# A change to a kernel

A Trainium2 kernel in raw Bass. Each change is traced through the code before it is run; then its result is given, and at the end why.

## The inputs

From the reference program:

~~~python
kernel_name = 'mk_metaformer_d1_conv_nhwc768_r4_23c597'
~~~

The reference program's inputs, by name, type and shape:

~~~text
x: float32 [2, 48, 48, 192]
L0_conv_registers: float32 [16, 192]
L0_conv_qkv_w: float32 [576, 192]
L0_conv_qkv_b: float32 [576]
L0_conv_out_w: float32 [192, 192]
L0_conv_out_b: float32 [192]
L0_ffn_gate_w: float32 [16, 192]
L0_ffn_w1: float32 [16, 512, 192]
L0_ffn_w2: float32 [16, 192, 512]
L0_ffn_w3: float32 [16, 512, 192]
L0_ffn_sw1: float32 [1024, 192]
L0_ffn_sw2: float32 [192, 1024]
L0_ffn_sw3: float32 [1024, 192]
~~~

## The kernel

This version passes the check below. Parts that the changes do not touch are left out, as marked.

~~~python
import itertools
import concourse.bass as bass
from concourse import mybir
from contextlib import ExitStack
def metaformer_block(nc, x, kv_reg_t, wqk, bqk, wv, bv, wo, bo, gate_t, w13a, w13b, w2, sw13, sw2,
                     ident, tri, mask_q, mask_k, token_ids, iota_e, iota_s, list_init, out):
    f32, bf16, i32 = mybir.dt.float32, mybir.dt.bfloat16, mybir.dt.int32
    ALU, ACT, AX = mybir.AluOpType, mybir.ActivationFunctionType, mybir.AxisListType
    ds = bass.ds
    D, SIDE, NB = 192, 48, 12
    BAND = 8 * SIDE
    T = NB * BAND
    NT = T // 128
    QR, QC, HALO = 8, 16, 3
    KR, KC = QR + 2 * HALO, QC + 2 * HALO
    NREG, H, E = 16, 12, 16
    NKEY = KR * KC
    CH = 110
    KW = 3 * CH
    PADT = HALO * SIDE
    KC0 = [min(max(QC * c - HALO, 0), SIDE - KC) for c in range(3)]
    HD = 16
    WR = QR * KC
    Q_PART, K_PART = (0, 0, 0, 1, 1, 2), (0, 1, 2, 0, 1, 0)
    EX, INTER = 16, 512
    SINTER = 1024
    SLOTS = 2 * T // 128 + EX
    V8, AHEAD = 8, 7
    USED = (2 * T - EX) // 128 + EX
    STEPS = -(-USED // V8)
    XW = 256
    ctx = ExitStack()
    with ctx:
        def sem(name):
            return ctx.enter_context(nc.semaphore(name))
        def sems(name, n):
            return [sem(f"{name}{i}") for i in range(n)]
        q_dram = nc.dram_tensor("q_dram", (3, 2, 96, NT, 128), bf16).ap()
        k_dram = nc.dram_tensor("k_dram", (3, 2, 96, 3, (T // SIDE + 2 * HALO) * KC), bf16).ap()
        kreg_dram = nc.dram_tensor("kreg_dram", (3, 2, 96, NREG), bf16).ap()
        v_dram = nc.dram_tensor("v_dram", (T + 2 * PADT, D), f32).ap()
        xn_dram = nc.dram_tensor("xn_dram", (T + 128, XW), f32).ap()
        xt_dram = nc.dram_tensor("xt_dram", (D, T), f32).ap()
        acc_dram = nc.dram_tensor("acc_dram", (T + 128, D), f32).ap()
        list_dram = nc.dram_tensor("list_dram", (128 * SLOTS, 2), i32).ap()
        top = nc.sbuf_usable_end // 64 * 64 - 128
        cursor = [(nc.sbuf_base + 63) // 64 * 64]
        def place(name, shape, dt, at=None):
            size = 2 if dt == bf16 else 4
            for n in shape[1:]:
                size *= n
            size = (size + 31) // 32 * 32
            where = cursor[0] if at is None else at[0]
            t = nc.alloc_sbuf_tensor_at(name, shape, dt, offset=where)
            if at is None:
                cursor[0] += size
            else:
                at[0] += size
            return t
        wqk_sb = place("wqk_sb", [96, 2, 4, 96], f32)
        bqk_sb = place("bqk_sb", [96, 4], f32)
# ... lines 62 to 78 left out
        at = [arena]
        ksp = place("ksp", [120, 3, H, KW], bf16, at)
        qsp = place("qsp", [120, 3, H, 128], bf16, at)
        a_qf = place("a_qf", [96, 2, 2, BAND], f32, at)
        a_kf = place("a_kf", [96, 2, 2, BAND], f32, at)
        a_qr = place("a_qr", [96, 2, 2, 3, 128], f32, at)
        a_kr = place("a_kr", [96, 2, 3, 2, WR], f32, at)
# ... lines 86 to 92 left out
        at = [arena]
        w13a_sb = place("w13a_sb", [128, EX, 2, INTER], f32, at)
        w13b_sb = place("w13b_sb", [128, EX, INTER], f32, at)
        s_h = place("s_h", [128, 8, BAND], f32, at)
        s_sg = place("s_sg", [128, 2, BAND], f32, at)
        stage = at[0]
        assert qk_end <= stage
        at = [stage]
# ... lines 101 to 104 left out
        sums = place("sums", [128, 3, H], f32, at)
# ... lines 106 to 120 left out
        a_xn = place("a_xn", [128, 2, 3, D], f32, at)
        a_xnT = place("a_xnT", [96, 2, 2, BAND], f32, at)
        a_v = place("a_v", [128, 2, 3, D], f32, at)
        a_st = place("a_st", [128, 3, 6], f32, at)
# ... lines 125 to 131 left out
        at = [stage]
        w2_sb = place("w2_sb", [128, EX, 4, D], f32, at)
        after_w2 = at[0]
        at = [stage]
# ... lines 136 to 150 left out
        slot_f = place("slot_f", [128, SLOTS], f32, at)
        assert at[0] <= after_w2
        at = [after_w2]
        c_x2 = place("c_x2", [128, 3, D], f32, at)
        at = [max(b_end, at[0])]
        sw13a_sb = place("sw13a_sb", [128, 2, SINTER], f32, at)
        sw13b_sb = place("sw13b_sb", [128, SINTER], f32, at)
        sw2_sb = place("sw2_sb", [128, 8, D], f32, at)
        c_x = place("c_x", [128, 2, 2, BAND], f32, at)
        assert at[0] <= top, at[0]
        at = [max(b_end, after_w2)]
        xg = place("xg", [128, V8, XW], f32, at)
        xa = place("xa", [128, 2, 128], f32, at)
        xb1 = place("xb1", [128, 2, 128], f32, at)
        xb3 = place("xb3", [128, 2, 128], f32, at)
        m_sg = place("m_sg", [128, 2, INTER], f32, at)
        m_h = place("m_h", [128, 2, INTER], f32, at)
        m_hT = place("m_hT", [128, 2, INTER], f32, at)
        ys = place("ys", [128, V8, D], f32, at)
        assert at[0] <= nc.sbuf_usable_end
        ps = ctx.enter_context(nc.psum_tensor("ps", [128, 8, 512], f32))
        s_const = sem("s_const")
        s_zero = sem("s_zero")
        s_pad = sem("s_pad")
        r_ps = sem("r_ps")
        r_k = sem("r_k")
        r_kst = sem("r_kst")
        s_bq = sem("s_bq")
        s_ksp = sem("s_ksp")
        r_v = sem("r_v")
        r_vin = sem("r_vin")
        s_kpad = sem("s_kpad")
        a_xld = sems("a_xld", 2)
        a_var = sem("a_var")
        a_pow = sem("a_pow")
        b_var = sem("b_var")
        b_pow = sem("b_pow")
        s_half = sem("s_half")
        s_oz = sem("s_oz")
        a_norm = sem("a_norm")
        a_xTps = sem("a_xTps")
        a_xnTev = sem("a_xnTev")
        a_qps = sems("a_qps", 2)
        a_qev = sems("a_qev", 2)
        a_kps = sems("a_kps", 2)
        a_kev = sems("a_kev", 2)
        a_q1, a_q2, a_q3, a_qres = (sem(f"a_{n}") for n in ("q1", "q2", "q3", "qres"))
        a_k1, a_k2, a_k3, a_kres = (sem(f"a_{n}") for n in ("k1", "k2", "k3", "kres"))
        a_st1 = sems("a_st1", 2)
        a_st23 = sems("a_st23", 2)
        a_vps = sems("a_vps", 2)
        a_vev = sems("a_vev", 2)
        a_vst = sems("a_vst", 2)
        dve_s = sem("dve_s")
        b_qld = sems("b_qld", 3)
        b_kld = sems("b_kld", 3)
        b_xld = sems("b_xld", 3)
        b_xb = sem("b_xb")
        b_vld = sems("b_vld", 3)
        b_S = sems("b_S", 2)
        b_O = sems("b_O", 2)
        b_nm = sem("b_nm")
        b_exp = sems("b_exp", 2)
        b_T = sems("b_T", 2)
        b_TevD = sem("b_TevD")
        b_TevA = sem("b_TevA")
        b_rsum = sem("b_rsum")
        b_R = sem("b_R")
        b_oraw = sem("b_oraw")
        b_oTev = sem("b_oTev")
        b_Pps = sem("b_Pps")
        b_x2 = sem("b_x2")
        b_xn2 = sem("b_xn2")
        b_xTevD = sem("b_xTevD")
        b_xTevA = sem("b_xTevA")
        b_lg = sem("b_lg")
        b_x2st = sems("b_x2st", 3)
        b_xn2st = sems("b_xn2st", 3)
        b_xTst = sems("b_xTst", 3)
        r_sub = sem("r_sub")
        r_exp = sem("r_exp")
        r_m = sem("r_m")
        r_tot = sem("r_tot")
        r_totc = sem("r_totc")
        r_rank = sem("r_rank")
        r_done = sem("r_done")
        l_init = sem("l_init")
        l_cp = sem("l_cp")
        l_sc = sems("l_sc", 2)
        l_back = sem("l_back")
        c_w = sem("c_w")
        c_xld = sems("c_xld", 2)
        c_x2ld = sem("c_x2ld")
        c_a = sem("c_a")
        c_b = sem("c_b")
        c_silu = sem("c_silu")
        c_h = sem("c_h")
        c_zps = sem("c_zps")
        c_z = sem("c_z")
        c_acc = sem("c_acc")
        d_w = sem("d_w")
        d_half = sem("d_half")
        d_g = sems("d_g", V8)
        d_xTps = sems("d_xTps", 2)
        d_xTev = sems("d_xTev", 2)
        d_a = sems("d_a", 2)
        d_b = sems("d_b", 2)
        d_silu = sems("d_silu", 2)
        d_h = sems("d_h", 2)
        d_hTps = sems("d_hTps", 2)
        d_hTev = sem("d_hTev")
        d_yps = sems("d_yps", 2)
        d_y = sem("d_y")
        d_sc = sem("d_sc")
        s_out = sem("s_out")
        passed_pool = sem("passed_pool")
        passed_dve = sem("passed_dve")
        pair_stage = place("pair_stage", [128, 2, 2, 2], i32, [top])
        idx_stage = place("idx_stage", [128, 2, 2], i32, [top + 64])
        def patch(dram, i, c, w):
            return dram[ds(i * BAND, BAND), :].rearrange("(r c) d -> r c d", c=SIDE)[
                :, QC * c:QC * (c + 1), 0:w]
        def head(p, hh):
            h = 2 * p + hh
            return h // 4, 32 * (h % 4)
        def back(i, c):
            return (i, c - 1) if c else (i - 1, 2)
        def back2(i, c):
            return (i, 0) if c == 2 else (i - 1, c + 1)
        def pair_back(i, c, p, k):
            if p >= k:
                return i, c, p - k
            return None if type(i) is int and i + c == 0 else (*back(i, c), p - k + 6)
        def tails(i, c):
            return min(3 * i + c, 2) if type(i) is int else 2
        def turns(eng, n, body, last=None, apart=1):
            for j in range(apart):
                body(j)
            with eng.Fori(apart, n - 1 if last else n) as j:
                body(j)
            if last:
                last(n - 1)
        def upto(n):
            return max(n + 1, 0) if type(n) is int else n + 1
        def one_back(u, j):
            return 1 - u, j + u - 1
        def windows(a):
            rows = a.rearrange("p g (r c) -> p (g r) c", c=SIDE)
            return [rows[:, :, KC0[c]:KC0[c] + KC] for c in range(3)]
        block = ctx.enter_context(nc.Block())
        @block.sync
        def _(sp):
            for dst, src in ((wqk_sb, wqk), (bqk_sb, bqk), (wv_sb, wv), (bv_sb, bv), (wo_sb, wo), (bo_sb, bo),
                             (gate_sb, gate_t), (ident_sb, ident), (tri_sb, tri.bitcast(bf16)),
                             (ids_sb, token_ids), (iotae_sb, iota_e), (iotas_sb, iota_s), (reg_t, kv_reg_t)):
                sp.dma_start(dst[:], src).then_inc(s_const, 16)
            sp.dma_start(list_dram.rearrange("(p s) w -> p (s w)", p=128), list_init).then_inc(l_init, 16)
            def load_band(n, u, j):
                sp.wait_ge(a_norm, upto(n - 2))
                sp.dma_start(a_x[:, u, :, :], x[ds(n * BAND, BAND), :].rearrange(
                    "(s p) d -> p s d", p=128)).then_inc(a_xld[u], 16)
            def store_parts(n, u, parts, stored):
                for s in parts:
                    sp.wait_ge((a_q1, a_q2, a_q3)[s], n + 1)
                    sp.dma_start(q_dram[s, :, :, ds(3 * n, 3), :].rearrange("g p c x -> p g (c x)"),
                                 a_qs[:, u, s, :, :, :].rearrange("p g c x -> p g (c x)")).then_inc(stored[u], 16)
                    sp.wait_ge((a_k1, a_k2, a_k3)[s], n + 1)
                    for g in range(2):
                        sp.dma_start(k_dram[s, g, :, :, ds(WR * n + HALO * KC, WR)],
                                     a_ks[:, u, s, :, g, :]).then_inc(stored[u], 16)
            sp.dma_start(qsp[96:120, :, :, :].rearrange("p c h x -> p (c h) x"),
                         mask_q.bitcast(bf16).unsqueeze(1).broadcast_to([24, 3 * H, 128])).then_inc(s_ksp, 16)
            load_band(0, 0, 0)
            load_band(1, 1, 0)
            sp.wait_ge(r_k, 1)
            sp.dma_start(kreg_dram.rearrange("s g p x -> p (s g) x"),
                         reg_ks[:, :, :, :].rearrange("p s g x -> p (s g) x")).then_inc(r_kst, 16)
            sp.wait_ge(r_kst, 16)
            for c in range(3):
                for b in range(6):
                    sp.dma_start(ksp[HD * b:HD * (b + 1), c, :, NKEY:NKEY + NREG],
                                 kreg_dram[K_PART[b]].rearrange("g (h d) x -> d (g h) x", d=HD)
                                 ).then_inc(s_ksp, 16)
            def store_1(n, u):
                store_parts(n, u, (0,), a_st1)
            def store_23(n, u):
                store_parts(n, u, (1, 2), a_st23)
            def bands(j):
                for u in range(2):
                    load_band(2 * j + u, u, j)
                    store_23(2 * j + u - 4, u)
                    store_1(2 * j + u - 2, u)
# ... lines 343 to 365 left out
            def tile_in(i, c):
# ... lines 367 to 375 left out
                sp.wait_ge(b_O[1], 3 * upto(3 * i + c - 3))
                keys = v_dram[ds(i * BAND, KR * SIDE), :].rearrange("(r c) d -> r c d", c=SIDE)
                for k in range(3):
                    rows = min(5, KR - 5 * k)
                    sp.dma_start(vst[0:rows * KC, c, k, :],
                                 keys[5 * k:5 * k + rows, KC0[c]:KC0[c] + KC, :]).then_inc(b_vld[c], 16)
            def tile_out(i, c):
                m = 3 * i + c
                sp.wait_ge(b_x2, m + 1)
                sp.dma_start(patch(acc_dram, i, c, D), x2[:, c, :]).then_inc(b_x2st[c], 16)
                sp.wait_ge(b_xn2, 2 * m + 2)
                sp.dma_start(patch(xn_dram, i, c, XW), xn2[:, c, :]).then_inc(b_xn2st[c], 16)
                sp.wait_ge(b_xTevD, m + 1)
                sp.wait_ge(b_xTevA, m + 1)
                sp.dma_start(xt_dram.rearrange("(k p) t -> p k t", k=2)[:, :, ds(m * 128, 128)],
                             xn2T[:, c, :, :]).then_inc(b_xTst[c], 16)
# ... lines 392 to 410 left out
            sp.wait_ge(b_S[0], 1)
            sp.dma_start(sw13a_sb[0:96, :, :], sw13[:, 0, :, :]).then_inc(c_w, 16)
            sp.dma_start(sw13a_sb[96:128, :, :], sw13[0:32, 1, :, :]).then_inc(c_w, 16)
            for k in range(2):
                sp.dma_start(sw13b_sb[64 * k:64 * (k + 1), :], sw13[32:96, 1, k, :]).then_inc(c_w, 16)
            sp.dma_start(sw2_sb[:], sw2).then_inc(c_w, 16)
            with sp.Fori(1, NB) as i:
# ... lines 418 to 427 left out
            def load_x(n):
                tokens = ds(n * BAND, BAND)
                sp.dma_start(c_x[:, n % 2, 0, :], xt_dram[0:128, tokens]).then_inc(c_xld[n % 2], 16)
                for k in range(2):
                    sp.dma_start(c_x[64 * k:64 * (k + 1), n % 2, 1, :],
                                 xt_dram[128:192, tokens]).then_inc(c_xld[n % 2], 16)
            NW = 2 * (NB - EX // 2)
# ... lines 435 to 459 left out
        def _(pool):
# ... lines 461 to 465 left out
            def load_q(i, c, blocks=range(6)):
                pool.wait_ge(b_S[1], 3 * upto(3 * i + c - 3))
                for b in blocks:
                    pool.dma_start(qsp[HD * b:HD * (b + 1), c, :, :],
                                   q_dram[Q_PART[b], :, :, ds(3 * i + c, 1), :].rearrange(
                                       "g (h d) n x -> d (g h) (n x)", d=HD)).then_inc(b_qld[c], 16)
            def store_v(j, tile=None, last=False):
                for u in range(2):
                    if not (last and u):
                        root_a(2 * j + u + 1)
                    if type(j) is not int or j or u:
                        second_q(*one_back(u, j))
                    pool.wait_ge(a_vev[0], 3 * j + 2 + u)
                    pool.wait_ge(a_vev[1], 3 * j + 1 + 2 * u)
                    pool.dma_start(v_dram[ds(PADT + (2 * j + u) * BAND, BAND), :].rearrange(
                        "(s p) d -> p s d", p=128), a_v[:, u, :, :]).then_inc(a_vst[u], 16)
                    if tile is not None:
                        if tile + u == 0:
                            pool.wait_ge(a_st1[0], 48)
                            pool.wait_ge(a_st23[0], 96)
                        load_q(0, tile, range(3 * u, 3 * u + 3))
            def second_q(u, j):
                pool.wait_ge(a_qres, 2 * j + u + 1)
                pool.wait_ge(a_st23[u], 96 * j)
                pool.sem_inc(passed_pool, 1)
                nc.gpsimd.tensor_copy(a_qs[:, u, 1, :, :, :].rearrange("p c g x -> p (c g x)"),
                                      a_qr[:, u, :, :, :].rearrange("p c g x -> p (c g x)")).then_inc(a_q2, 1)
            def root_a(n):
                pool.wait_ge(a_var, n + 1)
                nc.gpsimd.tensor_tensor(a_rs[:, :], a_ve[:, :], minus_half[:, :], ALU.pow).then_inc(a_pow, 1)
            root_a(0)
            turns(pool, NB // 2 - 1, store_v, lambda j: store_v(j, 0), apart=2)
            store_v(NB // 2 - 1, 1, True)
            second_q(1, NB // 2 - 1)
            pool.wait_ge(s_const, 16 * 13)
            def root(i, c):
                pool.wait_ge(b_var, 3 * i + c + 1)
                nc.gpsimd.tensor_tensor(b_rs[:, :], b_ve[:, :], minus_half[:, 0:1], ALU.pow).then_inc(b_pow, 1)
            def stage_tile(i, c):
                pool.wait_ge(b_xld[c], 16 * i + 16)
                pool.wait_ge(b_x2, upto(3 * i + c - 3))
                nc.gpsimd.tensor_tensor(xb[:, c, :], x_p[:, c, :], bo_sb[:, :], ALU.add).then_inc(b_xb, 1)
# ... lines 508 to 549 left out
            def gather(j):
                if j >= V8:
                    pool.wait_ge(d_xTps[j % 2], (j - V8) // 2 + 1)
                pool.sem_inc(passed_pool, 1)
                nc.gpsimd.indirect_dma_start(xg[:, j % V8, :], None, xn_dram, bass.IndirectOffsetOnAxis(
                    ap=lists[:, j, 0:1], axis=0)).then_inc(d_g[j % V8], 16)
            def add_rows(j):
                pool.wait_ge(d_y, j + 1)
                if j:
                    pool.wait_ge(d_sc, 16 * j)
                pool.sem_inc(passed_pool, 1)
                nc.gpsimd.indirect_dma_start(acc_dram, bass.IndirectOffsetOnAxis(
                    ap=lists[:, j, 0:1], axis=0), ys[:, j % V8, :], None,
                    compute_op=ALU.add).then_inc(d_sc, 16)
# ... lines 564 to 570 left out
        def _(act):
            act.wait_ge(s_const, 16 * 13)
            act.wait_ge(s_bq, 1)
            def xnT_out(u, j):
                act.wait_ge(a_xTps, 2 * j + u + 1)
                nc.scalar.copy(a_xnT[:, u, :, :], ps[0:96, 0:2, 0:BAND]).then_inc(a_xnTev, 1)
            def second_k(u, j):
                act.wait_ge(a_kres, 2 * j + u + 1)
                act.wait_ge(a_st23[u], 96 * j)
                nc.scalar.copy(a_ks[:, u, 1, :, :, :].rearrange("p c g x -> p (c g x)"),
                               a_kr[:, u, :, :, :].rearrange("p c g x -> p (c g x)")).then_inc(a_k2, 1)
            def qk_out(j, last=False):
                for u in range(2):
                    act.wait_ge(a_qres, upto(2 * j + u - 2))
                    act.wait_ge(a_kres, upto(2 * j + u - 2))
                    for g in range(2):
                        act.wait_ge(a_qps[g], 2 * j + u + 1)
                        nc.scalar.activation(a_qf[:, u, g, :], ps[0:96, 2 + g, 0:BAND], ACT.Identity,
                                             bias=bq_scaled[:, g:g + 1], scale=0.25).then_inc(a_qev[g], 1)
                        if g == 1:
                            if not (last and u):
                                xnT_out(1 - u, j + u)
                        act.wait_ge(a_kps[g], 2 * j + u + 1)
                        nc.scalar.activation(a_kf[:, u, g, :], ps[0:96, 4 + g, 0:BAND], ACT.Identity,
                                             bias=bqk_sb[:, 2 + g:3 + g]).then_inc(a_kev[g], 1)
                    if type(j) is not int or j or u:
                        second_k(*one_back(u, j))
                    act.wait_ge(a_st1[u], 48 * j)
# ... lines 599 to 609 left out
            xnT_out(0, 0)
            turns(act, NB // 2, qk_out, lambda j: qk_out(j, True), apart=2)
            second_k(1, NB // 2 - 1)
            def probsT_odd(i, c, p):
                n = 3 * i + c
                act.wait_ge(b_T[1], 6 * n + p + 1)
                if p == 1 and tails(i, c) > 1:
                    tail_xT(*back2(i, c))
                if type(n) is not int or n or p > 1:
                    act.wait_ge(b_O[p % 2], 3 * n + p // 2)
                nc.scalar.copy(probsT[0:CH, p % 2, 1, :], ps[0:CH, 5, 0:3 * 128]).then_inc(b_TevA, 1)
# ... lines 621 to 633 left out
            def tail_oraw(i, c):
                act.wait_ge(b_O[1], 3 * (3 * i + c) + 3)
                act.wait_ge(b_oTev, 3 * i + c)
                nc.scalar.copy(o_raw[:, :], ps[:, 6, 0:3 * 128]).then_inc(b_oraw, 1)
            def tail_xT(i, c):
                act.wait_ge(b_xTst[c], 16 * i)
                nc.scalar.copy(xn2T[:, c, 1, :], ps[0:96, 5, 384:512]).then_inc(b_xTevA, 1)
# ... lines 641 to 653 left out
            def silus(n):
                for q in range(8 * n, 8 * n + 8):
                    act.wait_ge(c_a, q + 1)
                    if q >= 2:
                        act.wait_ge(c_h, q - 1)
                    nc.scalar.activation(s_sg[:, q % 2, :], ps[:, 2 * (q % 3), 0:BAND], ACT.Silu).then_inc(c_silu, 1)
            def xT_split(v, g):
                q = V8 // 2 * g + v // 2
                act.wait_ge(d_xTps[v % 2], q + 1)
                act.wait_ge(d_b[v % 2], q)
                bank = 6 + v % 2
                nc.scalar.copy(xa[:, v % 2, :], ps[:, bank, 0:128]).then_inc(d_xTev[v % 2], 1)
                nc.scalar.copy(xb1[0:64, v % 2, :], ps[0:64, bank, 128:256]).then_inc(d_xTev[v % 2], 1)
                nc.scalar.copy(xb3[64:128, v % 2, :], ps[64:128, bank, 128:256]).then_inc(d_xTev[v % 2], 1)
            def d_step(g, n, last=False):
                for v in range(n):
                    q = V8 // 2 * g + v // 2
                    act.wait_ge(d_a[v % 2], q + 1)
                    act.wait_ge(d_h[v % 2], q)
                    nc.scalar.activation(m_sg[:, v % 2, :], ps[:, v % 2, :], ACT.Silu).then_inc(d_silu[v % 2], 1)
                    if not (last and v == n - 1):
                        xT_split((v + 1) % V8, g + (v + 1) // V8)
            for n in range(NB):
                silus(n)
            xT_split(0, 0)
            turns(act, STEPS, lambda g: d_step(g, V8), lambda g: d_step(g, USED - V8 * g, True))
        @block.vector
        def _(dve):
            start, steps = [0], [0]
            def count_from(n):
                start[0], steps[0] = n, 0
            def signal(ins):
                steps[0] += 1
                ins.then_inc(dve_s, 1)
            def signalled():
                dve.wait_ge(dve_s, start[0] + steps[0])
            def step(ins):
                signal(ins)
                signalled()
# ... lines 693 to 705 left out
            REG_STEPS = 4
            A_STEPS = 2
            def stats(n, u, j):
                count_from(REG_STEPS + A_STEPS * n)
                dve.wait_ge(a_xld[u], 16 * j + 16)
                for s in range(3):
                    ins = nc.vector.bn_stats(a_st[:, s, :], a_x[:, u, s, :])
                step(ins)
                dve.sem_inc(passed_dve, 1)
                for s in range(3):
                    ins = nc.vector.bn_aggr(a_mv[:, s, :], a_st[:, s, :])
                step(ins)
                nc.vector.tensor_scalar(a_ve[:, :], a_mv[:, :, 1], 1e-6, None, ALU.add).then_inc(a_var, 1)
            def normalize(n, u, j):
                dve.wait_ge(a_pow, n + 1)
                dve.wait_ge(a_xTps, upto(n - 2))
                for s in range(3):
                    ins = nc.vector.tensor_scalar(a_xn[:, u, s, :], a_x[:, u, s, :], a_mv[:, s, 0:1],
                                                  a_rs[:, s:s + 1], ALU.subtract, ALU.mult)
                ins.then_inc(a_norm, 1)
# ... lines 726 to 740 left out
            def third(u, j):
                for left, parts, second, made in ((a_qr, a_qs, a_q2, a_q3), (a_kr, a_ks, a_k2, a_k3)):
                    dve.wait_ge(second, 2 * j + u + 1)
                    nc.vector.tensor_tensor(*(a.rearrange("p c g x -> p (c g x)") for a in (
                        parts[:, u, 2, :, :, :], left[:, u, :, :, :], parts[:, u, 1, :, :, :])),
                        ALU.subtract).then_inc(made, 1)
            def v_out(j, last=False):
                for u in range(2):
                    n = 2 * j + u
                    before = type(j) is not int or j or u
                    def v_add(s):
                        w = 3 * u + s
                        dve.wait_ge(a_vps[w % 2], 3 * j + w // 2 + 1)
                        nc.vector.tensor_tensor(a_v[:, u, s, :], ps[:, 6 + w % 2, 0:D], bv_sb[:, :],
                                                ALU.add).then_inc(a_vev[w % 2], 1)
                    dve.wait_ge(a_vst[u], 16 * j)
                    v_add(0)
                    v_add(1)
                    if not (last and u):
                        stats(n + 1, 1 - u, j + u)
                        normalize(n + 1, 1 - u, j + u)
                    if type(j) is not int or j:
                        third(u, j - 1)
                    if before:
# ... lines 765 to 767 left out
            normalize(0, 0, 0)
            turns(dve, NB // 2, v_out, lambda j: v_out(j, True), apart=2)
            dve.wait_ge(a_vev[0], 3 * NB // 2)
            nc.vector.memset(ps[:, 6, :], 0.0).then_inc(s_oz, 1)
# ... lines 772 to 775 left out
            B_STEPS = 3
            def probsT_even(i, c, p):
                n = 3 * i + c
                dve.wait_ge(b_T[0], 6 * n + p + 1)
                if p == 1 and tails(i, c) > 1:
                    tail_xT(*back2(i, c))
                if p == 3 and tails(i, c) > 1:
                    tail_logits(n - 2)
                if type(n) is not int or n or p > 1:
                    dve.wait_ge(b_O[p % 2], 3 * n + p // 2)
                nc.vector.tensor_copy(probsT[0:CH, p % 2, 0, :], ps[0:CH, 4, 0:3 * 128]).then_inc(b_TevD, 1)
            def tail_sums(i, c):
                dve.wait_ge(b_exp[1], 3 * (3 * i + c) + 3)
                signal(nc.vector.reciprocal(rsum1[:, :], sums[:, c, :]))
            def tail_rsum(i, c):
                signalled()
                dve.wait_ge(b_R, 3 * i + c)
                nc.vector.tensor_copy(rsum[:, :, :], rsum1[:, :].unsqueeze(2).broadcast_to([128, H, 32])
                                      ).then_inc(b_rsum, 1)
            def tail_oT(i, c):
                dve.wait_ge(b_oraw, 3 * i + c + 1)
                dve.wait_ge(b_R, 3 * i + c + 1)
                dve.wait_ge(b_Pps, 3 * i + c)
                nc.vector.tensor_tensor(oT[:, :, :].rearrange("p a b -> p (a b)"), o_raw[:, :],
                                        ps[:, 7, 0:3 * 128], ALU.mult).then_inc(b_oTev, 1)
            def tail_x2(i, c):
                dve.wait_ge(b_Pps, 3 * i + c + 1)
                dve.wait_ge(b_xb, 3 * i + c + 1)
                dve.wait_ge(b_x2st[c], 16 * i)
                nc.vector.tensor_tensor(x2[:, c, :], ps[:, 7, 0:D], xb[:, c, :], ALU.add).then_inc(b_x2, 1)
            def tail_stats(i, c):
                dve.wait_ge(b_x2, 3 * i + c + 1)
                signal(nc.vector.bn_stats(b_st[:, :], x2[:, c, :]))
            def tail_mean():
                signalled()
                dve.sem_inc(passed_dve, 1)
                signal(nc.vector.bn_aggr(b_mv[:, :], b_st[:, :]))
            def tail_var():
                signalled()
                nc.vector.tensor_scalar(b_ve[:, :], b_mv[:, 1:2], 1e-5, None, ALU.add).then_inc(b_var, 1)
            def tail_norm(i, c):
                dve.wait_ge(b_pow, 3 * i + c + 1)
                dve.wait_ge(b_xn2st[c], 16 * i)
                for lo, hi, at0 in ((0, D, 0), (128, D, D)):
                    nc.vector.tensor_scalar(xn2[:, c, at0:at0 + hi - lo], x2[:, c, lo:hi], b_mv[:, 0:1],
                                            b_rs[:, 0:1], ALU.subtract, ALU.mult).then_inc(b_xn2, 1)
            def tail_xT(i, c):
                dve.wait_ge(b_xTst[c], 16 * i)
                nc.vector.tensor_copy(xn2T[:, c, 0, :], ps[0:96, 4, 384:512]).then_inc(b_xTevD, 1)
            def tail_logits(m):
                nc.vector.tensor_copy(logits[:, ds(m, 1), :].squeeze(1), ps[:, 4, 384:384 + E]).then_inc(b_lg, 1)
            def b_tile(i, c):
# ... lines 828 to 830 left out
                for p in range(6):
                    dve.wait_ge(b_S[p % 2], 3 * n + p // 2 + 1)
                    nc.vector.tensor_reduce(nmax[:, p % 2, :], ps[:, 2 * (p % 2):2 * (p % 2) + 2, 0:KW],
                                            AX.X, ALU.max, negate=True).then_inc(b_nm, 1)
                    if p == 5 and tails(i, c):
                        tail_x2(*back(i, c))
# ... lines 837 to 879 left out
            def wide(a):
                return a[:, :].unsqueeze(2).broadcast_to([128, NT, E])
            def narrow(a):
                return a.unsqueeze(1).broadcast_to([128, NT, E])
            def by_tile(a):
                return a[:].rearrange("p e n -> p n e")
            def flat(a):
                return a[:].rearrange("p e n -> p (e n)")
            half = E // 2 * NT
            v = nc.vector
            def scores_to_pairs():
# ... lines 891 to 910 left out
            def pairs_to_rows():
                dve.wait_ge(r_tot, 1)
                v.tensor_copy(flat(total).rearrange("p (a f) -> p a f", a=2), ps[:, 6:8, 0:half]
                              ).then_inc(r_totc, 1)
                dve.wait_ge(r_totc, 1)
# ... lines 916 to 926 left out
                yield v.tensor_tensor(flat(first_row).rearrange("p (a f) -> p a f", a=2),
                                      flat(first_row).rearrange("p (a f) -> p a f", a=2),
                                      ps[:, 6:8, 0:half], ALU.add)
                for k in range(2):
                    yield v.tensor_tensor(rt[5][:], rt[3 + k][:], by_tile(first_row), ALU.mult)
# ... lines 932 to 943 left out
            def take(route, n):
                for ins in itertools.islice(route, n):
                    step(ins)
            def band(n, route=(), pace=0):
                for m in range(8):
                    q = 8 * n + m
                    dve.wait_ge(c_silu, q + 1)
                    dve.wait_ge(c_b, q + 1)
                    v.tensor_tensor(s_h[:, m, :], s_sg[:, q % 2, :], ps[:, 2 * (q % 3) + 1, 0:BAND],
                                    ALU.mult).then_inc(c_h, 1)
                    take(route, pace)
                take(route, 99)
                for s in range(3):
                    w = 3 * n + s
                    dve.wait_ge(c_zps, w + 1)
                    dve.wait_ge(c_x2ld, 48 * n + 48)
                    v.tensor_tensor(c_x2[:, s, :], ps[:, 6 + w % 2, 0:D], c_x2[:, s, :], ALU.add).then_inc(c_z, 1)
# ... lines 961 to 974 left out
            def hT_out(v, g):
                q = V8 // 2 * g + v // 2
                dve.wait_ge(d_hTps[v % 2], q + 1)
                dve.wait_ge(d_yps[v % 2], q)
                nc.vector.tensor_copy(m_hT[:, v % 2, :], ps[:, 4, :]).then_inc(d_hTev, 1)
            def y_out(j, v, g):
                dve.wait_ge(d_yps[v % 2], V8 // 2 * g + v // 2 + 1)
                if type(j) is not int or j >= V8:
                    dve.wait_ge(d_sc, 16 * (j - V8 + 1))
                nc.vector.tensor_scalar(ys[:, v, :], ps[:, 5, 0:D], lists[:, ds(j, 1), 1].bitcast(f32), None,
                                        ALU.mult).then_inc(d_y, 1)
            def d_step(g, n, first=False):
                for v in range(n):
                    q = V8 // 2 * g + v // 2
                    pv, pg = ((v - 1), g) if v else (V8 - 1, g - 1)
                    if not (first and v == 0):
                        hT_out(pv, pg)
                    dve.wait_ge(d_silu[v % 2], q + 1)
                    dve.wait_ge(d_b[v % 2], q + 1)
                    dve.wait_ge(d_hTps[v % 2], q)
                    nc.vector.tensor_tensor(m_h[:, v % 2, :], m_sg[:, v % 2, :], ps[:, 2 + v % 2, :],
                                            ALU.mult).then_inc(d_h[v % 2], 1)
                    if not (first and v == 0):
                        y_out(V8 * g + v - 1, pv, pg)
            d_step(0, V8, True)
            d_step(1, V8)
            with dve.Fori(2, STEPS - 1) as g:
# ... lines 1002 to 1006 left out
        def _(pe):
            mm, tr = nc.tensor.matmul, nc.tensor.transpose
            pe.wait_ge(s_const, 16 * 13)
            for g in range(2):
                for c in range(2):
                    mm(ps[0:96, 2, NREG * g:NREG * (g + 1)], wqk_sb[:, c, 2 + g, :], reg_t[:, c, :],
                       start=c == 0, stop=c == 1)
            for c in range(2):
                ins = mm(ps[0:NREG, 3, 0:D], reg_t[:, c, :], wv_sb[:, c, :], start=c == 0, stop=c == 1)
            ins.then_inc(r_ps, 1)
            pe.wait_ge(r_k, 1)
            pe.wait_ge(r_v, 1)
            def transpose_x(n, u, j):
                pe.wait_ge(a_norm, n + 1)
                pe.wait_ge(a_xnTev, n)
                for c in range(2):
                    for s in range(3):
                        ins = tr(ps[0:96, c, 128 * s:128 * (s + 1)], a_xn[:, u, s, 96 * c:96 * (c + 1)],
                                 ident_sb[:, :])
                ins.then_inc(a_xTps, 1)
            def qkv(j, last=False):
                for u in range(2):
                    n = 2 * j + u
                    pe.wait_ge(a_xnTev, n + 1)
                    def v_mm(s):
                        w = 3 * u + s
                        pe.wait_ge(a_vev[w % 2], 3 * j + w // 2)
                        for c in range(2):
                            ins = mm(ps[:, 6 + w % 2, 0:D], a_xnT[:, u, c, 128 * s:128 * (s + 1)],
                                     wv_sb[:, c, :], start=c == 0, stop=c == 1)
                        ins.then_inc(a_vps[w % 2], 1)
                    v_mm(0)
                    v_mm(1)
                    for g in range(4):
                        if g == 3 and not (last and u):
                            transpose_x(n + 1, 1 - u, j + u)
                        made, used, bank = ((a_qps, a_qev, 2), (a_kps, a_kev, 4))[g % 2]
                        pe.wait_ge(used[g // 2], n)
                        for c in range(2):
                            ins = mm(ps[0:96, bank + g // 2, 0:BAND], wqk_sb[:, c, 2 * (g % 2) + g // 2, :],
                                     a_xnT[:, u, c, :], start=c == 0, stop=c == 1)
                        ins.then_inc(made[g // 2], 1)
                    v_mm(2)
            transpose_x(0, 0, 0)
            turns(pe, NB // 2, qkv, lambda j: qkv(j, True))
            for r in range(2):
                pe.wait_ge(a_qev[r], NB)
# ... lines 1054 to 1058 left out
            def scores(i, c, p):
                n = 3 * i + c
                if p == 0:
                    pe.wait_ge(b_qld[c], 96 * i + 96)
                    pe.wait_ge(b_kld[c], 112 * i + 112)
                pe.wait_ge(b_exp[p % 2], 3 * n + p // 2)
                for hh in range(2):
                    ins = mm(ps[:, 2 * (p % 2) + hh, 0:KW], qsp[0:120, c, 2 * p + hh, :],
                             ksp[0:120, c, 2 * p + hh, :], start=True, stop=True)
                ins.then_inc(b_S[p % 2], 1)
            def token_T(i, c, half):
                if half == 0:
                    pe.wait_ge(b_xn2, 2 * (3 * i + c) + 2)
                return tr(ps[0:96, 4 + half, 384:512], xn2[:, c, 96 * half:96 * (half + 1)], ident_sb[:, :])
            def gate(i, c):
                m = 3 * i + c
                pe.wait_ge(b_xTevD, m + 1)
                pe.wait_ge(b_xTevA, m + 1)
                for k in range(2):
                    ins = mm(ps[:, 4, 384:384 + E], xn2T[:, c, k, :], gate_sb[:, k, :], start=k == 0, stop=k == 1)
                return ins
            def probs_T(i, c, p):
                n = 3 * i + c
                last = type(i) is int and (i, c, p) == (NB - 1, 2, 5)
                pe.wait_ge(b_exp[p % 2], 3 * n + p // 2 + 1)
                for hh in range(2):
                    pe.wait_ge((b_TevD, b_TevA)[hh], 6 * n + p)
                    if p == 1 and tails(i, c) > 1:
                        token_T(*back2(i, c), hh)
                    if last:
                        token_T(i, 1, hh)
                    if p == 3 and tails(i, c) > 1 and hh == 0:
                        gate(*back2(i, c))
                    for k in range(3):
                        ins = tr(ps[0:CH, 4 + hh, 128 * k:128 * (k + 1)], probs[:, p % 2, hh, CH * k:CH * (k + 1)],
                                 ident_sb[:, :])
                    ins.then_inc(b_T[hh], 1)
            def values(i, c, p):
                n = 3 * i + c
                if p == 0:
                    pe.wait_ge(b_vld[c], 48 * i + 48)
                    pe.wait_ge(b_oraw, n)
                pe.wait_ge(b_TevD, 6 * n + p + 1)
                pe.wait_ge(b_TevA, 6 * n + p + 1)
                for k in range(3):
                    for hh in range(2):
                        h = 2 * p + hh
                        g, r = head(p, hh)
                        ins = mm(ps[r:r + 16, 6, 128 * g:128 * (g + 1)], vst[0:CH, c, k, 16 * h:16 * h + 16],
                                 probsT[0:CH, p % 2, hh, 128 * k:128 * (k + 1)], start=k == 0, stop=k == 2)
                ins.then_inc(b_O[p % 2], 1)
            def tail_R(i, c):
                m = 3 * i + c
                pe.wait_ge(b_rsum, m + 1)
                pe.wait_ge(b_x2, m)
                for g in range(3):
                    ins = tr(ps[:, 7, 128 * g:128 * (g + 1)],
                             rsum[:, 4 * g:4 * g + 4, :].rearrange("p h x -> p (h x)"), ident_sb[:, :])
                ins.then_inc(b_R, 1)
            def tail_proj(i, c):
                m = 3 * i + c
                pe.wait_ge(b_oTev, m + 1)
                tail_proj_g(0)
                tail_proj_g(1)
            def tail_proj_g(g):
                ins = mm(ps[:, 7, 0:D], oT[:, g, :], wo_sb[:, g, :], start=g == 0, stop=g == 2)
                if g == 2:
                    ins.then_inc(b_Pps, 1)
            def b_tile(i, c):
                for p in range(6):
                    scores(i, c, p)
                    if tails(i, c):
                        if p == 3:
                            tail_R(*back(i, c))
                        if p == 4:
                            tail_proj(*back(i, c))
                        if p == 5:
                            tail_proj_g(2)
                    if pair_back(i, c, p, 2):
                        probs_T(*pair_back(i, c, p, 2))
                    if pair_back(i, c, p, 3):
                        values(*pair_back(i, c, p, 3))
            for n in range(3):
                b_tile(0, n)
            with pe.Fori(1, NB) as i:
                for c in range(3):
                    b_tile(i, c)
            probs_T(NB - 1, 2, 4)
            values(NB - 1, 2, 3)
            probs_T(NB - 1, 2, 5)
            values(NB - 1, 2, 4)
            values(NB - 1, 2, 5)
            tail_R(NB - 1, 2)
            gate(NB - 1, 1).then_inc(b_T[0], 1)
            tail_proj(NB - 1, 2)
            tail_proj_g(2)
            for half in range(2):
                token_T(NB - 1, 2, half).then_inc(b_T[half], 1)
            gate(NB - 1, 2).then_inc(b_T[0], 1)
            def count_pairs(k, made):
                for a in range(2):
                    ins = mm(ps[:, 6 + a, 0:E // 2 * NT], tri_sb[:, k, :],
                             rt_m[:, E // 2 * a:E // 2 * (a + 1), :].rearrange("p e n -> p (e n)"),
                             start=True, stop=True)
                ins.then_inc(made, 1)
            def chunk_rows(n, m):
                q = 8 * n + m
                for k, used in enumerate((c_silu, c_h)):
                    if q >= 3:
                        pe.wait_ge(used, q - 2)
                    mm(ps[:, 2 * (q % 3) + k, 0:BAND], sw13a_sb[:, k, 128 * m:128 * (m + 1)],
                       c_x[:, n % 2, 0, :], start=True, stop=False)
            def chunk_tails(n, m):
                q = 8 * n + m
                for k, made in enumerate((c_a, c_b)):
                    half = slice(64 * k, 64 * (k + 1))
                    mm(ps[:, 2 * (q % 3) + k, 0:BAND], sw13b_sb[half, 128 * m:128 * (m + 1)],
                       c_x[half, n % 2, 1, :], start=False, stop=True).then_inc(made, 1)
            def band(n):
                pe.wait_ge(c_xld[n % 2], 48 * (n // 2) + 48)
                for m in range(0, 8, 2):
                    if n == 1 and m == 2:
                        pe.wait_ge(r_totc, 1)
                        count_pairs(0, r_rank)
                    chunk_rows(n, m)
                    chunk_rows(n, m + 1)
                    chunk_tails(n, m)
                    chunk_tails(n, m + 1)
                for s in range(3):
                    w = 3 * n + s
                    if w >= 2:
                        pe.wait_ge(c_z, w - 1)
                    if n == 1 and s == 0:
                        pe.wait_ge(c_h, 8 * n + 4)
                    for m in range(8):
                        if s == 0:
                            pe.wait_ge(c_h, 8 * n + m + 1)
                        ins = mm(ps[:, 6 + w % 2, 0:D], s_h[:, m, 128 * s:128 * (s + 1)], sw2_sb[:, m, :],
                                 start=m == 0, stop=m == 7)
                    ins.then_inc(c_zps, 1)
            pe.wait_ge(b_lg, NT)
            pe.wait_ge(c_w, 80)
            band(0)
            pe.wait_ge(r_m, 1)
            pe.wait_ge(c_z, 3)
            count_pairs(1, r_tot)
            for n in range(1, NB):
                band(n)
            pe.wait_ge(d_w, 48 * EX // 2)
            pe.wait_ge(r_done, 1)
            pe.wait_ge(d_half, 2)
            pe.wait_ge(c_z, 3 * NB)
            def x_T(v, g):
                q = V8 // 2 * g + v // 2
                pe.wait_ge(d_g[v], 16 * g + 16)
                pe.wait_ge(d_xTev[v % 2], 3 * q)
                for k in range(2):
                    ins = tr(ps[:, 6 + v % 2, 128 * k:128 * (k + 1)], xg[:, v, 128 * k:128 * (k + 1)], ident_sb[:, :])
                ins.then_inc(d_xTps[v % 2], 1)
            def h_T(v, g):
                q = V8 // 2 * g + v // 2
                pe.wait_ge(d_h[v % 2], q + 1)
                pe.wait_ge(d_hTev, V8 * g + v)
                for k in range(4):
                    ins = tr(ps[:, 4, 128 * k:128 * (k + 1)], m_h[:, v % 2, 128 * k:128 * (k + 1)], ident_sb[:, :])
                ins.then_inc(d_hTps[v % 2], 1)
            def y_mm(j, v, g):
                e = pe.value_load(slot_expert[0:1, ds(j, 1)], min_val=0, max_val=EX - 1)
                pe.wait_ge(d_hTev, j + 1)
                pe.wait_ge(d_y, j)
                for k in range(4):
                    ins = mm(ps[:, 5, 0:D], m_hT[:, v % 2, 128 * k:128 * (k + 1)],
                             w2_sb[:].rearrange("p e k d -> p (e k d)")[:, ds(e * (4 * D) + k * D, D)],
                             start=k == 0, stop=k == 3)
                ins.then_inc(d_yps[v % 2], 1)
            def d_step(g, n, first=False, last=False):
                for v in range(n):
                    j = V8 * g + v
                    q = V8 // 2 * g + v // 2
                    pv, pg = ((v - 1), g) if v else (V8 - 1, g - 1)
                    e = pe.value_load(slot_expert[0:1, ds(j, 1)], min_val=0, max_val=EX - 1)
                    wa = w13a_sb[:].rearrange("p e k d -> p (e k d)")
                    wb = w13b_sb[:].rearrange("p e d -> p (e d)")
                    pe.wait_ge(d_xTev[v % 2], 3 * q + 3)
                    for k, (half, used, made) in enumerate(((xb1, d_silu, d_a), (xb3, d_h, d_b))):
                        pe.wait_ge(used[v % 2], q)
                        mm(ps[:, 2 * k + v % 2, :], xa[:, v % 2, :], wa[:, ds(e * (2 * INTER) + k * INTER, INTER)],
                           start=True, stop=False)
                        mm(ps[:, 2 * k + v % 2, :], half[:, v % 2, :], wb[:, ds(e * INTER, INTER)],
                           start=False, stop=True).then_inc(made[v % 2], 1)
                        if k == 0:
                            if not (last and v == n - 1):
                                x_T((v + 1) % V8, g + (v + 1) // V8)
                            if not (first and v == 0):
                                h_T(pv, pg)
                    if not (first and v == 0):
                        y_mm(j - 1, pv, pg)
            x_T(0, 0)
            d_step(0, V8, True)
            with pe.Fori(1, STEPS - 1) as g:
                d_step(g, V8)
            d_step(STEPS - 1, USED - V8 * (STEPS - 1), last=True)
            h_T((USED - 1) % V8, STEPS - 1)
            y_mm(USED - 1, (USED - 1) % V8, STEPS - 1)
def _lay_out(x, L0_conv_registers, L0_conv_qkv_w, L0_conv_qkv_b, L0_conv_out_w, L0_conv_out_b,
             L0_ffn_gate_w, L0_ffn_w1, L0_ffn_w2, L0_ffn_w3, L0_ffn_sw1, L0_ffn_sw2, L0_ffn_sw3):
    import numpy as np
    def arr(a):
        return np.asarray(a)
    def halves(w):
        return np.ascontiguousarray(w.reshape(2, 96, -1).transpose(1, 0, 2))
    D, H = 192, 12
    qkv_w, qkv_b = arr(L0_conv_qkv_w), arr(L0_conv_qkv_b)
    wo = np.zeros((4, 32, 3, D), np.float32)
    wo[:, :16] = arr(L0_conv_out_w).T.reshape(3, 4, 16, D).transpose(1, 2, 0, 3)
    wo = wo.reshape(128, 3, D)
    o = {
        "x": arr(x).reshape(-1, D),
        "kv_reg_t": halves(arr(L0_conv_registers).T),
        "wqk": halves(qkv_w[:2 * D].T).reshape(96, 2, 4, 96),
        "bqk": np.ascontiguousarray(qkv_b[:2 * D].reshape(4, 96).T),
        "wv": halves(qkv_w[2 * D:].T),
        "bv": np.broadcast_to(qkv_b[2 * D:], (128, D)).copy(),
# ... lines 1282 to 1291 left out
    def bf(a):
        return (np.ascontiguousarray(a, np.float32).view(np.uint32) >> 16).astype(np.uint16)
    o["ident"] = np.eye(128, dtype=np.float32)
    t = np.arange(128)
# ... lines 1296 to 1301 left out
    for i in range(12):
        for c in range(3):
# ... lines 1304 to 1306 left out
            for r in range(8):
                lo = min(max(8 * (i % 6) + r - 3, 0), 41)
                mk[r, i, c, :308] = np.where((kr >= lo) & (kr < lo + 7), 0, -1e30)
            for q in range(16):
                lo = min(max(16 * c + q - 3, 0), 41)
                mk[8 + q, i, c, :308] = np.where((kc >= lo) & (kc < lo + 7), 0, -1e30)
    mk[:8, :, :, 324:] = -1e30
    o["mask_k"] = bf(mk.reshape(24, -1))
# ... lines 1315 to 1321 left out
    o["list_init"] = li.reshape(128, -1)
    return o
def kernel(**inputs):
    import concourse.bacc as _bacc
    from concourse import mybir as _mybir
    from concourse.bass_utils import run_bass_kernel_spmd as _run
    nc = _bacc.Bacc("TRN2", target_bir_lowering=False, num_devices=1)
    arrays, args = {}, []
    for name, a in _lay_out(**inputs).items():
        arrays[f"in_{name}"] = a
        args.append(nc.dram_tensor(f"in_{name}", a.shape, _mybir.dt.from_np(a.dtype), kind="ExternalInput").ap())
    out = nc.dram_tensor("out", (4608, 192), _mybir.dt.float32, kind="ExternalOutput").ap()
    metaformer_block(nc, *args, out)
    r = _run(nc, [arrays], core_ids=[0])
    return r.results[0]["out"].reshape(2, 48, 48, 192)
~~~

## The check

Each version is built for the chip and then run in the instruction-level simulator with its race detector on. The run must end, and the outputs must be finite and agree with the reference within bounds. A version can fail by a data race, a semaphore race, a deadlock, NaN or inf, wrong values, a read of memory that it has not written, or a refusal by the build. The simulator fills memory that was never written with NaN and refuses most reads of bytes that still belong to an earlier tile.

## Change 1, to the kernel above

~~~diff
--- before.py
+++ after.py
@@ -243,6 +243,8 @@
         c_x2ld = sem("c_x2ld")
         c_a = sem("c_a")
         c_b = sem("c_b")
+        c_lo = sem("c_lo")
+        c_hi = sem("c_hi")
         c_silu = sem("c_silu")
         c_h = sem("c_h")
         c_zps = sem("c_zps")
@@ -1161,29 +1163,40 @@
                              rt_m[:, E // 2 * a:E // 2 * (a + 1), :].rearrange("p e n -> p (e n)"),
                              start=True, stop=True)
                 ins.then_inc(made, 1)
-            def chunk_rows(n, m):
+            def part(n, m, k, half, first=False):
+                bank = 2 * ((8 * n + m) % 3) + k
+                return mm(ps[:, bank, 0:BAND], sw13a_sb[half, k, 128 * m:128 * (m + 1)], c_x[half, n % 2, 0, :],
+                          start=first, stop=not first)
+            def tail(n, m, k, half):
+                bank = 2 * ((8 * n + m) % 3) + k
+                return mm(ps[:, bank, 0:BAND], sw13b_sb[half, 128 * m:128 * (m + 1)], c_x[half, n % 2, 1, :],
+                          start=False, stop=False)
+            lo, hi = slice(0, 64), slice(64, 128)
+            def chunk_two_thirds(n, m):
                 q = 8 * n + m
-                for k, used in enumerate((c_silu, c_h)):
-                    if q >= 3:
-                        pe.wait_ge(used, q - 2)
-                    mm(ps[:, 2 * (q % 3) + k, 0:BAND], sw13a_sb[:, k, 128 * m:128 * (m + 1)],
-                       c_x[:, n % 2, 0, :], start=True, stop=False)
-            def chunk_tails(n, m):
+                if q >= 3:
+                    pe.wait_ge(c_silu, q - 2)
+                    pe.wait_ge(c_h, q - 2)
+                part(n, m, 0, lo, first=True)
+                part(n, m, 1, hi, first=True)
+                tail(n, m, 0, lo).then_inc(c_lo, 1)
+                tail(n, m, 1, hi).then_inc(c_hi, 1)
+            def chunk_rest(n, m):
                 q = 8 * n + m
-                for k, made in enumerate((c_a, c_b)):
-                    half = slice(64 * k, 64 * (k + 1))
-                    mm(ps[:, 2 * (q % 3) + k, 0:BAND], sw13b_sb[half, 128 * m:128 * (m + 1)],
-                       c_x[half, n % 2, 1, :], start=False, stop=True).then_inc(made, 1)
+                pe.wait_ge(c_hi, q + 1)
+                part(n, m, 1, lo).then_inc(c_b, 1)
+                pe.wait_ge(c_lo, q + 1)
+                part(n, m, 0, hi).then_inc(c_a, 1)
             def band(n):
                 pe.wait_ge(c_xld[n % 2], 48 * (n // 2) + 48)
                 for m in range(0, 8, 2):
                     if n == 1 and m == 2:
                         pe.wait_ge(r_totc, 1)
                         count_pairs(0, r_rank)
-                    chunk_rows(n, m)
-                    chunk_rows(n, m + 1)
-                    chunk_tails(n, m)
-                    chunk_tails(n, m + 1)
+                    chunk_two_thirds(n, m)
+                    chunk_two_thirds(n, m + 1)
+                    chunk_rest(n, m)
+                    chunk_rest(n, m + 1)
                 for s in range(3):
                     w = 3 * n + s
                     if w >= 2:
~~~

### Trace

1. The hunks in order.
   - Hunk 1 adds two semaphores, `c_lo` and `c_hi`.
   - Hunk 2 replaces `chunk_rows` and `chunk_tails` with `part`, `tail`, `lo, hi`, `chunk_two_thirds` and `chunk_rest`. It touches PSUM banks 0 to 5, `sw13a_sb`, `sw13b_sb`, `c_x`, and the semaphores `c_silu`, `c_h`, `c_lo`, `c_hi`, `c_b` and `c_a`.
   - The end of hunk 2 calls them in `band` as two-thirds, two-thirds, rest, rest.

2. Semaphore budget. The declarations come to 147 names with the lists expanded: 104 through `l_back`, 13 from `c_w` to `d_half`, and 30 after that. Two more make 149; the core has 256, of which some are reserved.

3. Arithmetic. Does each bank still receive the whole contraction?
   - The gate bank, k=0, gets `part(n, m, 0, lo, first=True)` for rows 0..63 of x, `tail(n, m, 0, lo)` for rows 128..191, and `part(n, m, 0, hi)` for rows 64..127. That is 192 rows, each once.
   - The other bank, k=1, gets hi rows 64..127, tail hi, then lo rows 0..63.
   - The tails rely on the loads: `sw13b_sb[64 * k:64 * (k + 1), :]` receives `sw13[32:96, 1, k, :]`, so partitions 0..63 hold the k=0 tail and 64..127 the k=1 tail. `c_x[64 * k:..., n % 2, 1, :]` receives `xt_dram[128:192]` for both k. The pairing lo with 0 and hi with 1 matches.
   - `sw13a_sb` is filled by 0:96 and 96:128, so both new half slices are written. `c_w` reaches 80 after five DMAs, and PE waits for 80.

4. Operand legality. `sw13a_sb[half, k, 128*m:...]` is 64 by 128, and `c_x[half, n % 2, 0, :]` is 64 by 384. They share start partition 0 or 64. The output has 128 partitions and 384 fp32 columns, 1536 bytes, inside one bank. Tails of this shape were already present at both halves. The names `lo`, `hi`, `part` and `tail` are local to the PE function and clash with nothing printed there.

5. Accumulation flags. Per bank the order is start=True, then start=False, then start=False with stop=True. Does the start on another bank harm anything? The Trainium skill's PSUM page says that a first matmul clears bits only in its own bank on the quadrants written. Banks 2*(q%3) and 2*(q%3)+1 differ, so gate and up sums are separate. The lo start and lo tail share a row tile and are queued in order, as are the hi pair. The third matmul finds the bits set and adds.

6. Row tiles in one bank. The PSUM page warns that two TensorE writes from different row tiles into one bank collide unless synchronised. Take q=0, banks 0 and 1.
   - Lo start goes to bank 0 and hi start to bank 1, which differ. Tail lo goes to bank 0 with `c_lo` to 1, and tail hi to bank 1 with `c_hi` to 1.
   - q=1 does the same on banks 2 and 3, with both counts going to 2.
   - Rest 0: `pe.wait_ge(c_hi, q + 1)` waits for 1, then the lo part writes bank 1, whose hi writes are finished. `pe.wait_ge(c_lo, q + 1)` waits for 1, then the hi part writes bank 0, whose lo writes are finished.
   - Rest 1 waits for 2 and 2, then uses banks 3 and 2.
   Each increment sits on the producing matmul, so it is a completion signal. Every crossing has its own wait.

7. Reuse of a bank by the next start. At q=3 (banks 0 and 1) PE waits `c_silu` >= 1 and `c_h` >= 1.
   - `c_silu` 1 follows `c_a` 1, the last write of bank 0, and ACT's read of it.
   - `c_h` 1 follows `c_b` 1 and `c_silu` 1, and DVE's read of bank 1.
   So the lo start at q=3 is ordered after the hi part of q=0. Middle trip q=50 has 50%3=2, banks 4 and 5, last used by q=47; the waits are 48 and 48, which is chunk 47 done. Last trip q=95 waits 93, chunk 92, also banks 4 and 5.

8. The first use of banks 0 to 5, q=0..2, has no reuse wait. Phase B scores in banks 0..3 were read before `b_exp`, which the last `probs_T` calls wait for. Bank 4's final logits are covered by `pe.wait_ge(b_lg, NT)`. Bank 5's last `xn2T` read is covered by `b_xTevA` in `gate`. This closes for half-row matmuls as for full ones.

9. Consumers. ACT waits `c_a` >= q+1. That increment is on the hi part of bank A, issued only after `c_lo` proved the lo writes landed. DVE waits `c_b` >= q+1 on the lo part of bank B, issued after `c_hi`. Each therefore sees all three contributions.

10. Semaphore ordering. `c_lo` and `c_b` are always raised from the lo tile, `c_hi` and `c_a` from the hi tile. Within each, increments follow program order, and the TensorE page says that matmuls complete in program order. A wait for q+1 may see q+2, but q+2 follows q+1. No clear exists.

11. Deadlock. The two reuse waits now both stand before the first matmul of a chunk. For even q the second two-thirds call, chunk q+1, waits for `c_silu` and `c_h` >= q-1, so for chunk q-2. Its rest was issued in the previous pair. For q=2: chunk 3 waits for 1, and rest 0 is already out. The last pair, 94 and 95, waits for chunks 91 and 92, whose rests are out. At n=1, m=2, `count_pairs` still stands between complete pairs. ACT's silu waits for `c_h` >= q-1, which depends only on older chunks. DVE needs `c_b`, now issued before `c_a`. No cycle.

12. `s_h` overwrite. DVE writes `s_h[:, m, :]` for band n+1 after `c_b` and `c_silu`, the latter after `c_a`. Do these still imply that the projection matmuls of band n finished reading? Those use all 128 rows and precede the new half matmuls in program order, and completion follows program order. Both halves overlap their row groups as well.

13. Reload of `c_x`. The new last reader of a chunk is `part(n, m, 0, hi).then_inc(c_a, 1)`, while before it was the `c_b` matmul. The question is whether `load_x(n + 2)` is guarded by `c_b` alone: then the hi part at m=7 could still read `c_x[64:128, n % 2, 0, :]` as the DMA writes. The caller of `load_x` is among the left-out lines, so its wait cannot be quoted. A guard on `c_h`, `c_zps`, `c_z` or `c_a` would cover the read: `c_h` needs both `c_silu` and `c_b`, and the projections follow all the parts. This stays an open risk, not a finding.

14. Neighbours on PE after the chunks: projections and `count_pairs` write banks 6 and 7 with full rows, never touched by half-row matmuls here. Phase D waits `c_z` at 36, past all chunk reads.

15. Weighing. The sum is complete, the flags are right, and no wait cycle appears. The riskiest new access is the lo part into the bank that the hi tile filled, closed by `pe.wait_ge(c_hi, q + 1)`, with `pe.wait_ge(c_lo, q + 1)` as its mirror. The remaining doubt is the unseen guard of `c_x`, since `c_b` is no longer last; if it failed there, it would be a data race. The printed lines support a forecast that the version passes.

Verdict before the run: it passes the check (chance of passing: 72 in 100).

### Result

The version passed the check. It also gave the right result on a Trainium2 chip.

## Why change 1 passed

A near version failed with a data race:

~~~text
PsumBankConflict: PSUM bank conflict (core 0): PE WRITE(ps) and the earlier PE WRITE(ps) both use PSUM bank 1, partitions 0-31, and nothing orders them: the earlier instruction is PE instruction #3634 and engine PE is only synchronized with PE instructions through #3630. PSUM collision: two Tensor Engine matmuls from different row tiles (stationary operands at SBUF partitions 64 and 0, tiling mode 64x128) write the same PSUM bank quadrant (partitions 0-127 and 0-127) without ordering. The PE array runs different row tiles of one tiling mode concurrently; on trn2 this is NRT error 1004 (PSUM_COLLISION) at 4 or more fp32 columns per matmul and silently wrong sums at 1-2 columns.
[cut]
~~~

From that version to this one:

~~~diff
--- before.py
+++ after.py
@@ -244,4 +244,6 @@
         c_a = sem("c_a")
         c_b = sem("c_b")
+        c_lo = sem("c_lo")
+        c_hi = sem("c_hi")
         c_silu = sem("c_silu")
         c_h = sem("c_h")
@@ -1162,31 +1164,38 @@
                              start=True, stop=True)
                 ins.then_inc(made, 1)
-            def chunk(n, m):
+            def part(n, m, k, half, first=False):
+                bank = 2 * ((8 * n + m) % 3) + k
+                return mm(ps[:, bank, 0:BAND], sw13a_sb[half, k, 128 * m:128 * (m + 1)], c_x[half, n % 2, 0, :],
+                          start=first, stop=not first)
+            def tail(n, m, k, half):
+                bank = 2 * ((8 * n + m) % 3) + k
+                return mm(ps[:, bank, 0:BAND], sw13b_sb[half, 128 * m:128 * (m + 1)], c_x[half, n % 2, 1, :],
+                          start=False, stop=False)
+            lo, hi = slice(0, 64), slice(64, 128)
+            def chunk_two_thirds(n, m):
                 q = 8 * n + m
-                bank = 2 * (q % 3)
-                cols = slice(128 * m, 128 * (m + 1))
-                lo, hi = slice(0, 64), slice(64, 128)
-                def part(k, half, first=False, last=False):
-                    return mm(ps[:, bank + k, 0:BAND], sw13a_sb[half, k, cols], c_x[half, n % 2, 0, :],
-                              start=first, stop=last)
-                def tail(k, half):
-                    return mm(ps[:, bank + k, 0:BAND], sw13b_sb[half, cols], c_x[half, n % 2, 1, :],
-                              start=False, stop=False)
                 if q >= 3:
                     pe.wait_ge(c_silu, q - 2)
                     pe.wait_ge(c_h, q - 2)
-                part(0, lo, first=True)
-                part(1, hi, first=True)
-                tail(0, lo)
-                tail(1, hi)
-                part(1, lo, last=True).then_inc(c_b, 1)
-                part(0, hi, last=True).then_inc(c_a, 1)
+                part(n, m, 0, lo, first=True)
+                part(n, m, 1, hi, first=True)
+                tail(n, m, 0, lo).then_inc(c_lo, 1)
+                tail(n, m, 1, hi).then_inc(c_hi, 1)
+            def chunk_rest(n, m):
+                q = 8 * n + m
+                pe.wait_ge(c_hi, q + 1)
+                part(n, m, 1, lo).then_inc(c_b, 1)
+                pe.wait_ge(c_lo, q + 1)
+                part(n, m, 0, hi).then_inc(c_a, 1)
             def band(n):
                 pe.wait_ge(c_xld[n % 2], 48 * (n // 2) + 48)
-                for m in range(8):
+                for m in range(0, 8, 2):
                     if n == 1 and m == 2:
                         pe.wait_ge(r_totc, 1)
                         count_pairs(0, r_rank)
-                    chunk(n, m)
+                    chunk_two_thirds(n, m)
+                    chunk_two_thirds(n, m + 1)
+                    chunk_rest(n, m)
+                    chunk_rest(n, m + 1)
                 for s in range(3):
                     w = 3 * n + s
~~~

Each up-projection or gate bank is now written from two row tiles. `part(n, m, 1, hi, first=True)` and `tail(n, m, 1, hi)` use partitions 64 to 127. `part(n, m, 1, lo)` then adds into the same bank from partitions 0 to 63. The PSUM page and the message give the rule: different row tiles of one tiling mode must not write one bank quadrant unordered.

`tail(n, m, 1, hi).then_inc(c_hi, 1)` with `pe.wait_ge(c_hi, q + 1)` orders that crossing; `c_lo` does the same for bank k=0. Crossings at reuse are ordered by `pe.wait_ge(c_silu, q - 2)` and `pe.wait_ge(c_h, q - 2)`.

The near version had `tail(1, hi)` followed by `part(1, lo, last=True)` with no wait between. Its message names bank 1, operands at partitions 64 and 0, mode 64x128, and an earlier instruction #3634 with synchronization only through #3630. The pair is likely `tail(1, hi)` and `part(1, lo, last=True)` of a chunk with q % 3 == 0. The TensorE page says that matmuls start and complete in program order, yet the checker and the PSUM page do not accept that as ordering two writes into one bank quadrant from different row tiles of one tiling mode.

The sum stays whole: each bank gets three 64-row pieces, one `start`, then two adds.

The trace in hindsight. The forecast was right. Step 6 decided it by matching every crossing inside a chunk to a completion wait, and step 7 closed the crossings at bank reuse. Recounted: 147 + 2 = 149 semaphores; five loads give `c_w` 80; q = 50 waits for 48 and q = 95 for 93. Step 13 rested on the left-out caller of `load_x`. The race detector found nothing there, which settles that doubt for the simulator; the right result of the one chip run does not prove the guard. Steps 10 and 12 lean on matmuls completing in program order, which the TensorE page states.

To carry over. When a matmul's contraction is split into row tiles of one tiling mode that share a PSUM bank and quadrant, check that each change of row tile in that bank, within a group and at bank reuse, is ordered after the other tile's last write by a wait on its completion or an explicit drain.
